# A change to a kernel

A Trainium2 kernel in raw Bass. Each change is traced through the code before it is run; then its result is given, and at the end why.

## The inputs

From the reference program:

~~~python
kernel_name = 'mk_gnn_preln_d4_gnn_r8_d707d7'
~~~

The reference program's inputs, by name, type and shape:

~~~text
x: float32 [12500, 64]
src: int32 [400000]
dst: int32 [400000]
edge_attr_16: float32 [400000, 16]
edge_attr_64: float32 [400000, 64]
edge_type_16: int32 [400000]
edge_weight1: float32 [400000, 1]
L0_gnn_weight: float32 [16, 64, 64]
L1_gnn_M_W: float32 [64, 128]
L1_gnn_M_b: float32 [64]
L1_gnn_U_W: float32 [64, 128]
L1_gnn_U_b: float32 [64]
L2_gnn_weight: float32 [16, 64, 64]
L3_gnn_eps: float32 []
L3_gnn_We: float32 [16, 64]
L3_gnn_be: float32 [64]
L3_gnn_W1: float32 [64, 64]
L3_gnn_b1: float32 [64]
L3_gnn_W2: float32 [64, 64]
L3_gnn_b2: float32 [64]
L3_gnn_gamma: float32 [64]
L3_gnn_beta: float32 [64]
~~~

## The kernel

This version passes the check below. Parts that the changes do not touch are left out, as marked.

~~~python
from contextlib import ExitStack
import concourse.bass as bass
from concourse import mybir
F32 = mybir.dt.float32
BF16 = mybir.dt.bfloat16
I32 = mybir.dt.int32
ALU = mybir.AluOpType
ACT = mybir.ActivationFunctionType
AX = mybir.AxisListType
P = 128
N = 12500
E = 400000
D = 64
R = 16
FE = 16
NB = -(-N // P)
# ... lines 17 to 25 stand in the diff
RING2 = 8
QUADS = -(-((E + NB * (QT * P - 1)) // (QT * P)) // (G // QT * RING2)) * (G // QT * RING2)
GROUPS2 = QUADS * QT // G
SLOTS2 = QUADS * QT * P
EPS = 1e-5
ARENA = 53200
R_GIDX, R_SRC, R_SLOT = 0, 1, 2
R_W, R_DSTL = 3, 4
R_ONE, R_EA, R_SRCL = 5, 6, 22
R_Q = 24
RW = 88
MW = D + 1 + FE
PARTS = 3
ROW = PARTS * MW + 1
SKIP = 1 << 20
# ... lines 41 to 54 stand in the diff
        step(i)
def wait_earlier(engine, semaphore, value):
    if not isinstance(value, int) or value > 0:
        engine.wait_ge(semaphore, value)
class Semaphores:
    def __init__(self, nc):
# ... lines 61 to 68 left out
class Buffers:
    def __init__(self, arena, at=0):
        self.arena, self.at = arena, at
    def take(self, words, dt=F32):
        ap = self.arena[:, self.at:self.at + words]
        self.at += words
        return ap if dt == F32 else ap.bitcast(dt)
def build(nc, a, out):
# ... lines 77 to 83 stand in the diff
        arena = ctx.enter_context(nc.sbuf_tensor("arena", [P, ARENA], F32))
        consts = Buffers(arena)
        iotaf = consts.take(P)
        ident = consts.take(P)
        iotab = consts.take(P // 2, BF16)
        identb = consts.take(P // 2, BF16)
# ... lines 90 to 96 stand in the diff
        b = Buffers(arena, base)
# ... lines 98 to 133 stand in the diff
    tri, nums, nbias = b.take(P), b.take(NB + 1), b.take(NB + 1)
    gd, gs = b.take(NB + 1), b.take(NB + 1)
    cnt, tiles, incl, ti, wide = (b.take(WIDE) for _ in range(5))
    ti = ti.bitcast(I32)
# ... lines 138 to 143 stand in the diff
    qps = psum[:, 2048:2048 + QUADS]
    rect = rec.rearrange("(g p j) w -> g j p w", p=P, j=G)
    quads = rec2.rearrange("(g p j t) w -> g j p (t w)", p=P, t=QT, j=G // QT)
    FULL = E // (G * P)
    FILLS = (GROUPS - FULL) * G + (GROUPS2 - FULL) * (G // QT)
    s_src, s_dst, s_rest, s_iota, s_pad, s_fill, s_filled = (
        sem("r_" + n) for n in ("src", "dst", "rest", "iota", "pad", "fill", "filled"))
    s_v, s_ks, s_kd, s_hist, s_sign, s_cnt, s_pre, s_last, s_tge, s_tps, s_blk = (
        sem("r_" + n) for n in ("v", "ks", "kd", "hist", "sign", "cnt", "pre", "last", "tge", "tps", "blk"))
    k3 = keys.rearrange("p (t k) -> p t k", k=KEYS)
    TC, QC = ([(c, min(512, n - c)) for c in range(0, n, 512)] for n in (TILES, QUADS))
# ... lines 155 to 161 stand in the diff
    with nc.Block() as block:
        @block.sync
        def _(sp):
            sp.dma_start(ints[:, COLS:2 * COLS], a["src"]).then_inc(s_src, 16)
            sp.dma_start(key, a["dst"]).then_inc(s_dst, 16)
# ... lines 167 to 169 left out
            with sp.Fori(FULL, GROUPS) as g:
                for j in range(G):
                    sp.dma_start(rect[bass.ds(g, 1), j:j + 1].rearrange("g j p w -> (g j p) w"), pad).then_inc(s_fill, 16)
            with sp.Fori(FULL, GROUPS2) as g:
                for j in range(G // QT):
                    sp.dma_start(quads[bass.ds(g, 1), j:j + 1].rearrange("g j p w -> (g j p) w"), padq).then_inc(s_fill, 16)
# ... lines 176 to 181 left out
        def _(pool):
            nc.gpsimd.iota(iotaf, [[1, P]], base=0, channel_multiplier=0, allow_small_or_imprecise_dtypes=True).then_inc(s_iota, 1)
            nc.gpsimd.iota(pidx, [[0, 1]], base=0, channel_multiplier=1, allow_small_or_imprecise_dtypes=True).then_inc(s_iota, 1)
            nc.gpsimd.iota(nums, [[1, NB + 1]], base=0, channel_multiplier=0, allow_small_or_imprecise_dtypes=True).then_inc(s_iota, 1)
            nc.gpsimd.iota(tio, [[1, TILES]], base=0, channel_multiplier=0, allow_small_or_imprecise_dtypes=True).then_inc(s_iota, 1)
# ... lines 187 to 219 left out
        def _(dve):
            chain = [0]
            def link(ins):
                chain[0] += 1
                ins.then_inc(s_v, 1)
                dve.wait_ge(s_v, chain[0])
# ... lines 226 to 251 left out
            with dve.Fori(0, DV) as i:
                v.tensor_scalar(eq, k3[:, :, 0], nums[:, bass.ds(i, 1)], None, ALU.is_equal, ALU.add,
                                accum_out=cnt[:, bass.ds(i, 1)]).then_inc(s_hist, 1)
# ... lines 255 to 263 left out
            link(v.tensor_tensor(cnt[:, DV:NB], gd[:, DV:NB], gd[:, DV + 1:NB + 1], ALU.subtract))
            link(v.tensor_tensor(cnt[:, NB:WIDE], gs[:, 0:NB], gs[:, 1:NB + 1], ALU.subtract))
            v.tensor_scalar(cnt[:, DV:WIDE], cnt[:, DV:WIDE], 0.5, None, ALU.mult).then_inc(s_cnt, 1)
            dve.wait_ge(s_pre, 1)
            quantum = (P, QT * P)
            part = [slice(0, NB), slice(NB, WIDE)]
            for k in range(KEYS):
                link(v.tensor_scalar(tiles[:, part[k]], tot[:, part[k]], float(quantum[k] - 1), None, ALU.add))
# ... lines 272 to 285 stand in the diff
            v.tensor_scalar(l2[:, :, 1:2], ti3[:, 0:NB], G - 1, None, ALU.bitwise_and).then_inc(s_last, 1)
            link(v.tensor_scalar(q2[:, :, 0:1], ti3[:, NB:WIDE], (G // QT).bit_length() - 1, None, ALU.arith_shift_right))
            link(v.tensor_scalar(q2[:, :, 1:2], ti3[:, NB:WIDE], G // QT - 1, None, ALU.bitwise_and))
            link(v.tensor_tensor(incl, incl, tiles, ALU.subtract))
            for k in range(KEYS):
                link(v.scalar_tensor_tensor(off[:, part[k]], incl[:, part[k]], float(quantum[k]), pre[:, part[k]], ALU.mult, ALU.add))
            for k in range(KEYS):
                link(v.tensor_tensor(wide[:, part[k]], incl[:, part[k]], ident[:, 0:NB], ALU.mult))
                link(v.tensor_reduce(col[k], wide[:, part[k]], AX.X, ALU.add))
            v.tensor_scalar(qge, tio[:, 0:QUADS], col[1], None, ALU.is_ge).then_inc(s_tge, 1)
            v.tensor_scalar(tge, tio, col[0], None, ALU.is_ge).then_inc(s_tge, 1)
            dve.wait_ge(s_tps, 1)
            v.tensor_scalar(blks, qps, -float(1 + P - NB), float(MW), ALU.add, ALU.mult).then_inc(s_blk, 1)
            for j, (c, w) in enumerate(TC):
                dve.wait_ge(s_tps, j + 2)
# ... lines 301 to 306 stand in the diff
    w0, tb, hb, ht = b.take(R * D), b.take(R * D), b.take(D), b.take(P)
    s_x, s_w0, s_v, s_sum, s_std, s_hb, s_ht, s_hc, s_tm, s_ta, s_tv, s_out = (
        sem("t0_" + n) for n in ("x", "w", "v", "sum", "std", "hb", "t", "tc", "mm", "ca", "cv", "out"))
    ps_h, ps_w = psum[0:D, 1024:1024 + P], psum[:, 1536:1536 + R * D]
    half = R * D // 2
    whole = N // P
    x3 = x.rearrange("p (b f) -> p b f", f=D)
    recs = [b.take(CG * RW) for _ in range(SG)]
# ... lines 315 to 318 left out
    hot = [b.take(CG * WIDE // 2, BF16) for _ in range(3)]
# ... lines 320 to 323 left out
    s_ld = [sem(f"s_ld{g}") for g in range(SG)]
    s_sc, s_q, s_av, s_qv = ([sem(f"s_{n}{g}") for g in range(SG)] for n in ("sc", "q", "av", "qv"))
    s_w, s_z, s_const = (sem("s_" + n) for n in ("w", "z", "const"))
    s_begun = sem("s_begun")
    s_hot, s_run, s_sel, s_red, s_ord, s_quad = (sem("k_" + n) for n in ("hot", "run", "sel", "red", "ord", "quad"))
    psq = [psum[:, 512 * k:512 * k + CG * D] for k in range(2)]
    run = psum[:, 2560:2560 + 2 * WIDE]
    nums = psum[:, 3072:3072 + NB]
# ... lines 332 to 339 left out
    with nc.Block() as block:
        @block.sync
        def _(sp):
# ... lines 343 to 348 left out
            def load(i, g):
                wait_earlier(sp, s_q[g], i)
                wait_earlier(sp, s_av[g], i)
                sp.dma_start(edge[g], edges[bass.ds(i * SG + g, 1)].rearrange("o p w -> (o p) w")).then_inc(s_ld[g], 16)
            def pad_last_quad(i):
                sp.load(at, lasts[0:1, bass.ds(i * 2, 2)])
                group = sp.snap(at[0], min_val=0, max_val=GROUPS2 - 1)
# ... lines 356 to 482 left out
            def link(ins):
                chain[0] += 1
                ins.then_inc(s_v, 1)
                dve.wait_ge(s_v, chain[0])
            def one_hots(m, g):
                keyw = keys[:, bass.ds(m * (CG * KEYS), CG * KEYS)].rearrange("p (t o) -> p t o", o=1).to_broadcast([P, CG * KEYS, NB])
                v.tensor_tensor(buf[g].rearrange("p (t w) -> p t w", w=NB), numsw, keyw, ALU.is_equal).then_inc(s_hot, 1)
            def take(m, g, n):
                dve.wait_ge(s_run, m * TAKES + n + 1)
                if n == 0:
                    wait_earlier(dve, s_red, m - 1)
                w = min(2, CG - 2 * n) * WIDE
                v.tensor_tensor(prod[g][:, 2 * n * WIDE:2 * n * WIDE + w], run[:, 0:w], buf[g][:, 2 * n * WIDE:2 * n * WIDE + w],
                                ALU.mult).then_inc(s_sel, 1)
# ... lines 497 to 572 left out
            def step(i):
                for g in range(SG):
                    pool.wait_ge(s_av[g], i + 1)
                    pool.wait_ge(s_qv[g], i + 1)
                    pool.sem_inc(s_begun)
                    for j in range(CG):
                        nc.gpsimd.indirect_dma_start(rec, bass.IndirectOffsetOnAxis(ap=stage[g][:, j:j + 1], axis=0),
                                                     recs[g][:, j * RW:(j + 1) * RW], None).then_inc(s_sc[g], 16)
# ... lines 581 to 585 left out
def layer_norm(nc, dve, link, s_sum, s_std, n, src, xc, sq, small, relu, blocks=NB):
# ... lines 587 to 590 left out
    wide = lambda t: t.rearrange("p (b o) -> p b o", o=1).to_broadcast([P, NB, D])
# ... lines 592 to 602 left out
def tables_stage(nc, sem, a, name, b, psum, identb, epsc, x, acc, h, how, weight, dest, hparts):
# ... lines 604 to 609 left out
    hb, ht = ([b.take(P, BF16) for _ in range(2)] for _ in range(2))
    tb = [b.take(width) for _ in range(2)]
    s_v, s_sum, s_std, s_h, s_w, s_wp = (sem(f"{name}_{n}") for n in ("v", "sum", "std", "h", "w", "wp"))
    s_hb, s_t, s_tc, s_mm, s_ca, s_cv, s_out = ([sem(f"{name}_{n}{k}") for k in range(2)] for n in ("hb", "t", "tc", "mm", "ca", "cv", "out"))
    s_begun = sem(f"{name}_begun")
    ps_t = [psum[:, 512 * k:512 * k + 2 * P] for k in range(2)]
    ps_m = [psum[:, 1024 + 1024 * k:1024 + 1024 * k + width] for k in range(2)]
    half = min(512, width)
    last_pair = NB // 2 - 1
    with nc.Block() as block:
# ... lines 620 to 624 left out
                def step(i):
                    for k in range(2):
                        sp.wait_ge(s_ca[k], i + 1)
                        if width > 512:
                            sp.wait_ge(s_cv[k], i + 1)
                        sp.dma_start(dest[bass.ds(i * (2 * P) + k * P, P), :], tb[k]).then_inc(s_out[k], 16)
# ... lines 631 to 637 left out
                def step(i):
                    for k in range(2):
                        wait_earlier(pool, s_t[k], i)
                        pool.sem_inc(s_begun)
                        at = i * (2 * PARTS * D) + k * PARTS * D
                        nc.gpsimd.tensor_copy(hb[k][:, 0:PARTS * D], hparts[:, bass.ds(at, PARTS * D)])
                        nc.gpsimd.tensor_copy(hb[k][:, PARTS * D:2 * P], hparts[:, bass.ds(at + 2 * D, D)]).then_inc(s_hb[k], 1)
# ... lines 645 to 650 left out
                def step(i):
                    for k in range(2):
                        act.wait_ge(s_mm[k], i + 1)
                        wait_earlier(act, s_out[k], i * 16)
                        nc.scalar.copy(tb[k][:, 0:half], ps_m[k][:, 0:half]).then_inc(s_ca[k], 1)
                peeled(act, NB // 2, step)
        @block.tensor
        def _(pe):
            def turn(i, k):
                pe.wait_ge(s_hb[k], i + 1)
                wait_earlier(pe, s_tc[k], i)
                nc.tensor.matmul(ps_t[k][:, 0:P], hb[k][:, 0:P], identb, start=True, stop=True)
                nc.tensor.matmul(ps_t[k][:, P:2 * P], hb[k][:, P:2 * P], identb, start=True, stop=True).then_inc(s_t[k], 1)
            def products(i, k):
# ... lines 665 to 669 left out
                for n, (left, right) in enumerate(pairs):
                    for c in range(0, width, half):
                        last = nc.tensor.matmul(ps_m[k][:, c:c + half], left, right[:, c:c + half], start=n == 0, stop=n == len(pairs) - 1)
# ... lines 673 to 675 left out
                def step(i, more=True):
                    turn(i, 1)
                    products(i, 0)
                    if more:
                        turn(i + 1, 0)
                    products(i, 1)
# ... lines 682 to 685 left out
        def _(dve):
            v = nc.vector
            chain = [0]
            def link(ins):
                chain[0] += 1
                ins.then_inc(s_v, 1)
                dve.wait_ge(s_v, chain[0])
# ... lines 693 to 705 left out
            h3, rest = h.rearrange("p (b f) -> p b f", f=D), sq.rearrange("p (b f) -> p b f", f=D)
# ... lines 707 to 712 left out
            def copy_turned(i, k):
                dve.wait_ge(s_t[k], i + 1)
                wait_earlier(dve, s_mm[k], i)
                v.tensor_copy(ht[k], ps_t[k]).then_inc(s_tc[k], 1)
            def copy_product(i, k):
                if width > 512:
                    dve.wait_ge(s_mm[k], i + 1)
                    wait_earlier(dve, s_out[k], i * 16)
                    v.tensor_copy(tb[k][:, half:width], ps_m[k][:, half:width]).then_inc(s_cv[k], 1)
            if width:
                def step(i, more=True):
                    copy_turned(i, 1)
                    copy_product(i, 0)
                    if more:
                        copy_turned(i + 1, 0)
                    copy_product(i, 1)
# ... lines 729 to 762 stand in the diff
                                                     bass.IndirectOffsetOnAxis(ap=idx[:, j, field:field + 1], axis=0)).then_inc(s_g[q], 16)
            peeled(pool, TURNS, step)
            step(TURNS, REST)
# ... lines 766 to 817 stand in the diff
            step(TURNS, REST, ahead=False)
            add_group(TURNS, REST - 1)
# ... lines 820 to 845 stand in the diff
    uw, ub = b.take(D), b.take(D)
    cat, ct = ([b.take(P) for _ in range(2)] for _ in range(2))
    pos = [b.take(D) for _ in range(2)]
    s_w, s_cat, s_t, s_ct, s_mm, s_b, s_x = (sem(f"u_{n}") for n in ("w", "cat", "t", "ct", "mm", "b", "x"))
    ps_t = [psum[:, 512 * k:512 * k + P] for k in range(2)]
    ps_m = [psum[:, 1024 + 512 * k:1024 + 512 * k + D] for k in range(2)]
    with nc.Block() as block:
        @block.sync
        def _(sp):
            sp.dma_start(uw, a["uw"]).then_inc(s_w, 16)
            sp.dma_start(ub, a["ub"].to_broadcast([P, D])).then_inc(s_w, 16)
        @block.scalar
        def _(act):
            def step(i):
                for k in range(2):
                    wait_earlier(act, s_t, i * 2 + k)
                    nc.scalar.copy(cat[k][:, 0:D], h[:, bass.ds(i * (2 * D) + k * D, D)])
                    nc.scalar.copy(cat[k][:, D:P], acc[:, bass.ds(i * (2 * D) + k * D, D)]).then_inc(s_cat, 1)
                    act.wait_ge(s_t, i * 2 + (k + 1))
                    wait_earlier(act, s_mm, i * 2 + k)
                    nc.scalar.copy(ct[k], ps_t[k]).then_inc(s_ct, 1)
            peeled(act, NB // 2, step)
        @block.tensor
        def _(pe):
            pe.wait_ge(s_w, 32)
            def step(i):
                for k in range(2):
                    pe.wait_ge(s_cat, i * 2 + (k + 1))
                    nc.tensor.transpose(ps_t[k], cat[k], ident).then_inc(s_t, 1)
                    pe.wait_ge(s_ct, i * 2 + (k + 1))
                    wait_earlier(pe, s_b, i * 2 + k)
                    nc.tensor.matmul(ps_m[k], ct[k], uw, start=True, stop=True).then_inc(s_mm, 1)
            peeled(pe, NB // 2, step)
        @block.vector
        def _(dve):
            v = nc.vector
            dve.wait_ge(s_w, 32)
            def step(i):
                for k in range(2):
                    xb = x[:, bass.ds(i * (2 * D) + k * D, D)]
                    dve.wait_ge(s_mm, i * 2 + (k + 1))
                    wait_earlier(dve, s_x, i * 2 + k)
                    v.tensor_tensor(pos[k], ps_m[k], ub, ALU.add).then_inc(s_b, 1)
# ... lines 889 to 1005 stand in the diff
    s_ld, s_place, s_hot, s_mm = ([sem(f"c_{n}{q}") for q in range(RING2)] for n in ("ld", "place", "hot", "mm"))
    s_add = sem("c_add")
    rec2g = rec2.rearrange("(g p j) w -> g p (j w)", p=P, j=G)
    GQ = G // QT
    ps = [[psum[:, 512 * (GQ * q + u):512 * (GQ * q + u) + MW] for u in range(GQ)] for q in range(RING)]
    with nc.Block() as block:
        @block.sync
        def _(sp):
            def step(i):
                for q in range(RING2):
                    wait_earlier(sp, s_mm[q], i)
                    sp.dma_start(rows[q], rec2g[bass.ds(i * RING2 + q, 1)].rearrange("o p w -> (o p) w")).then_inc(s_ld[q], 16)
            peeled(sp, GROUPS2 // RING2, step)
        @block.vector
        def _(dve):
            v = nc.vector
            regs = [dve.alloc_register(f"c_at{j}") for j in range(RING2 * GQ)]
            v.memset(acc2, 0.0).then_inc(s_add, 1)
            def add_group(i, q):
                if q == 0:
                    dve.load(regs, blks[0:1, bass.ds(i * (RING2 * GQ), RING2 * GQ)])
                ats = [dve.snap(regs[q * GQ + u], min_val=0, max_val=(NB - 1) * MW) for u in range(GQ)]
                dve.wait_ge(s_mm[q], i + 1)
                for u in range(GQ):
                    block_sum = acc2[:, bass.ds(ats[u], MW)]
                    dve.wait_ge(s_add, i * (RING2 * GQ) + (q * GQ + u + 1))
                    v.tensor_tensor(block_sum, block_sum, ps[q % RING][u], ALU.add).then_inc(s_add, 1)
            def step(i):
                for q in range(RING2):
                    dve.wait_ge(s_place[q], i + 1)
                    wait_earlier(dve, s_mm[q], i)
                    for j in range(G):
                        last = v.tensor_scalar(hot[q][:, j * P:(j + 1) * P], iotab, place[q][:, j:j + 1], None, ALU.is_equal)
# ... lines 1039 to 1048 left out
            def step(i):
                for q in range(RING2):
                    act.wait_ge(s_ld[q], i * 16 + 16)
                    wait_earlier(act, s_hot[q], i)
                    nc.scalar.copy(place[q].rearrange("p (j o) -> p j o", o=1),
                                   rows[q].rearrange("p (j w) -> p j w", w=ROW)[:, :, ROW - 1:ROW]).then_inc(s_place[q], 1)
            peeled(act, GROUPS2 // RING2, step)
        @block.tensor
        def _(pe):
            def step(i):
                for q in range(RING2):
                    pe.wait_ge(s_hot[q], i + 1)
                    wait_earlier(pe, s_add, i * (RING2 * GQ) + ((q - RING + 1) * GQ + 1))
                    for j in range(G):
                        for k in range(PARTS):
                            at = j * ROW + k * MW
                            last = nc.tensor.matmul(ps[q % RING][j // QT], hot[q][:, j * P:(j + 1) * P], rows[q][:, at:at + MW],
# ... lines 1066 to 1068 left out
def last_stage(nc, sem, a, b, psum, ident, epsc, x, acc, h, acc2, out):
    sq = b.take(NB * D)
    small = [b.take(NB) for _ in range(3)]
    web, w1, w2, b1, b2, gam, bet, ep = b.take(D), b.take(P), b.take(D), b.take(1), b.take(D), b.take(D), b.take(D), b.take(1)
# ... lines 1073 to 1076 left out
    s_w, s_v, s_m, s_s, s_st, s_a, s_ht, s_u, s_ut, s_o, s_ob, s_sum, s_std, s_x, s_out = (sem("z_" + n) for n in names)
# ... lines 1078 to 1101 left out
            def link(ins):
                chain[0] += 1
                ins.then_inc(s_v, 1)
                dve.wait_ge(s_v, chain[0])
# ... lines 1106 to 1186 left out
    groups = COLS // CG
# ... lines 1188 to 1215 left out
~~~

## The check

Each version is built for the chip and then run in the instruction-level simulator with its race detector on. The run must end, and the outputs must be finite and agree with the reference within bounds. A version can fail by a data race, a semaphore race, a deadlock, NaN or inf, wrong values, a read of memory that it has not written, or a refusal by the build. The simulator fills memory that was never written with NaN and refuses most reads of bytes that still belong to an earlier tile.

## Change 1, to the kernel above

~~~diff
--- before.py
+++ after.py
@@ -17,9 +17,8 @@
 COLS = E // P
 G = 8
 RING = 4
-TILES = -(-((E + NB * (P - 1)) // P) // (G * RING)) * G * RING
+TILES = -(-(E // P + NB) // (G * RING)) * G * RING
 GROUPS = TILES // G
-ITERS = GROUPS // RING
 SLOTS = TILES * P
 NPAD = NB * P
 QT = 4
@@ -41,14 +40,13 @@
 CG = 5
 SG = 5
 SIT = COLS // (CG * SG)
-RG = 6
 AHEAD = 2
 KEYS = 2
 EQ = 3 * P
 EW = EQ + CG * FE
 WIDE = KEYS * NB
 DV = 86
-SPARE = -(-NB // G)
+RS = 8
 def peeled(engine, count, step):
     step(0)
     with engine.Fori(1, count) as i:
@@ -77,7 +75,7 @@
     ctx = ExitStack()
     with ctx:
         sem = Semaphores(nc)
-        rec = nc.dram_tensor("rec", (SLOTS + SPARE * G * P, RW), F32).ap()
+        rec = nc.dram_tensor("rec", (SLOTS, RW), F32).ap()
         rec2 = nc.dram_tensor("rec2", (SLOTS2, ROW), BF16).ap()
         table = nc.dram_tensor("table", (NPAD, R * D), F32).ap()
         ptable = nc.dram_tensor("ptable", (NPAD, D), F32).ap()
@@ -90,7 +88,8 @@
         ones = consts.take(P)
         pidx = consts.take(1)
         epsc = consts.take(1)
-        blkd = consts.take(TILES, I32)
+        offd = consts.take(TILES, I32)
+        grpd = consts.take(GROUPS, I32)
         blks = consts.take(QUADS, I32)
         base = consts.at
         psum = ctx.enter_context(nc.psum_tensor("psum", [P, 4096], F32))
@@ -98,36 +97,38 @@
         ints, flts, srcl = b.take(2 * COLS, I32), b.take(2 * COLS), b.take(COLS)
         keys, off, padq = b.take(COLS, BF16), b.take(WIDE), b.take(QT * ROW // 2, BF16)
         lasts = b.take(2 * NB, I32)
-        starts_stage(nc, sem, a, Buffers(arena, b.at), psum, iotaf, ident, iotab, identb, ones, pidx, epsc, blkd, blks,
+        starts_stage(nc, sem, a, Buffers(arena, b.at), psum, iotaf, ident, iotab, identb, ones, pidx, epsc, offd, grpd, blks,
                      ints, flts, srcl, keys, off, padq, lasts, rec, rec2)
         sem.end_stage()
         x = arena[:, ARENA - NB * D:ARENA]
         record_stage(nc, sem, a, b, psum, iotaf, ident, identb, epsc, ints, flts, srcl, keys, off, padq, lasts, x, rec, rec2, table)
         sem.end_stage()
         b = Buffers(arena, base)
-        acc, h = b.take(NB * D), b.take(NB * D)
+        acc, h = b.take((NB + G - 1) * D), b.take(NB * D)
+        sums = acc[:, 0:NB * D]
+        reach = arena[:, b.at:b.at + (NB + G - 1) * PARTS * D // 2].bitcast(BF16)
         shared = b.take(NB * PARTS * D // 2)
         hparts, acc2 = shared.bitcast(BF16), shared[:, 0:NB * MW]
-        gather_layer(nc, sem, "g0", Buffers(arena, b.at), psum, iotaf, blkd, acc, rec, table, R_GIDX, True, False)
+        gather_layer(nc, sem, "g0", Buffers(arena, b.at), psum, iotaf, identb, offd, grpd, acc, rec, table, R_GIDX, True, False)
         sem.end_stage()
-        tables_stage(nc, sem, a, "t1", Buffers(arena, b.at), psum, identb, epsc, x, acc, h, "relu", a["mh"], ptable, hparts)
+        tables_stage(nc, sem, a, "t1", Buffers(arena, b.at), psum, identb, epsc, x, sums, h, "relu", a["mh"], ptable, hparts)
         sem.end_stage()
-        gather_layer(nc, sem, "g1", Buffers(arena, b.at), psum, iotaf, blkd, acc, rec, ptable, R_SRC, False, True)
+        gather_layer(nc, sem, "g1", Buffers(arena, b.at), psum, iotaf, identb, offd, grpd, acc, rec, ptable, R_SRC, False, True)
         sem.end_stage()
-        update_stage(nc, sem, a, Buffers(arena, b.at), psum, ident, x, acc, h)
+        update_stage(nc, sem, a, Buffers(arena, b.at), psum, ident, x, sums, h)
         sem.end_stage()
-        tables_stage(nc, sem, a, "t2", Buffers(arena, b.at), psum, identb, epsc, x, acc, h, None, a["w2"], table, hparts)
+        tables_stage(nc, sem, a, "t2", Buffers(arena, b.at), psum, identb, epsc, x, sums, h, None, a["w2"], table, hparts)
         sem.end_stage()
-        gather_layer(nc, sem, "g2", Buffers(arena, b.at), psum, iotaf, blkd, acc, rec, table, R_GIDX, False, False)
+        gather_layer(nc, sem, "g2", Buffers(arena, b.at), psum, iotaf, identb, offd, grpd, acc, rec, table, R_GIDX, False, False)
         sem.end_stage()
-        tables_stage(nc, sem, a, "t3", Buffers(arena, b.at), psum, identb, epsc, x, acc, h, "add", None, None, hparts)
+        tables_stage(nc, sem, a, "t3", Buffers(arena, b.at), psum, identb, epsc, x, sums, h, "add", None, None, hparts)
         sem.end_stage()
-        scatter_messages(nc, sem, Buffers(arena, b.at), psum, iotab, identb, blkd, hparts, rec, rec2)
+        scatter_messages(nc, sem, Buffers(arena, b.at), psum, iotaf, identb, offd, grpd, reach, rec, rec2)
         sem.end_stage()
         source_sums(nc, sem, Buffers(arena, b.at), psum, iotab, blks, acc2, rec2)
         sem.end_stage()
-        last_stage(nc, sem, a, Buffers(arena, b.at), psum, ident, epsc, x, acc, h, acc2, out)
-def starts_stage(nc, sem, a, b, psum, iotaf, ident, iotab, identb, ones, pidx, epsc, blkd, blks,
+        last_stage(nc, sem, a, Buffers(arena, b.at), psum, ident, epsc, x, sums, h, acc2, out)
+def starts_stage(nc, sem, a, b, psum, iotaf, ident, iotab, identb, ones, pidx, epsc, offd, grpd, blks,
                  ints, flts, srcl, keys, off, padq, lasts, rec, rec2):
     key, tmp = b.take(COLS, I32), b.take(COLS, I32)
     eq, junk = (b.take(COLS // 2 + 1, BF16)[:, 0:COLS] for _ in range(2))
@@ -138,6 +139,7 @@
     col = [b.take(1) for _ in range(KEYS)]
     tio, tge, qge = b.take(TILES), b.take(TILES), b.take(QUADS)
     pad, last = b.take(RW), b.take(2 * NB, I32)
+    blkd = b.take(TILES, I32)
     assert b.at <= ARENA
     pre, tot = psum[:, 0:WIDE], psum[:, 512:512 + WIDE]
     tps = [psum[:, 1024 + 512 * k:1536 + 512 * k] for k in range(2)]
@@ -155,7 +157,7 @@
     def pad_last_tiles(engine, lo, hi, at):
         with engine.Fori(lo, hi) as i:
             engine.load(at, last[0:1, bass.ds(i * 2, 2)])
-            group = engine.snap(at[0], min_val=0, max_val=GROUPS + SPARE - 1)
+            group = engine.snap(at[0], min_val=0, max_val=GROUPS - 1)
             place = engine.snap(at[1], min_val=0, max_val=G - 1)
             tile = rect[bass.ds(group, 1), bass.ds(place, 1)].rearrange("g j p w -> (g j p) w")
             engine.dma_start(tile, pad).then_inc(s_filled, 16)
@@ -272,14 +274,11 @@
             link(v.tensor_copy(ti, tiles))
             for k in range(KEYS):
                 link(v.tensor_scalar(ti[:, part[k]], ti[:, part[k]], quantum[k].bit_length() - 1, None, ALU.arith_shift_right))
+            link(v.tensor_scalar(ti[:, 0:NB], ti[:, 0:NB], 1, None, ALU.max))
             link(v.tensor_copy(tiles, ti))
             for k in range(KEYS):
                 link(v.tensor_tensor_scan(incl[:, part[k]], tiles[:, part[k]], tiles[:, part[k]], 0.0, ALU.add, ALU.max))
-            link(v.tensor_scalar(ti[:, NB:WIDE], incl[:, NB:WIDE], -1.0, 0.0, ALU.add, ALU.max))
-            link(v.tensor_scalar(wide[:, 0:NB], tiles[:, 0:NB], 0.0, None, ALU.is_equal))
-            link(v.scalar_tensor_tensor(wide[:, NB:WIDE], incl[:, 0:NB], -1.0, nums[:, 0:NB], ALU.mult, ALU.add))
-            link(v.scalar_tensor_tensor(wide[:, 0:NB], wide[:, NB:WIDE], float(TILES + 1), wide[:, 0:NB], ALU.add, ALU.mult))
-            link(v.scalar_tensor_tensor(ti[:, 0:NB], incl[:, 0:NB], -1.0, wide[:, 0:NB], ALU.add, ALU.add))
+            link(v.tensor_scalar(ti, incl, -1.0, 0.0, ALU.add, ALU.max))
             ti3 = ti.rearrange("p (b o) -> p b o", o=1)
             l2, q2 = (t.rearrange("p (b o) -> p b o", o=2) for t in (last, lasts))
             link(v.tensor_scalar(l2[:, :, 0:1], ti3[:, 0:NB], G.bit_length() - 1, None, ALU.arith_shift_right))
@@ -301,6 +300,10 @@
                 v.tensor_scalar(blkd[:, c:c + w], tps[j % 2][:, 0:w], -float(1 + P - NB), float(D),
                                 ALU.add, ALU.mult).then_inc(s_blk, 1)
             dve.wait_ge(s_blk, len(TC) + 1)
+            blk3, off3 = (t.rearrange("p (g j) -> p g j", j=G) for t in (blkd, offd))
+            firsts = blk3[:, :, 0:1]
+            v.tensor_copy(grpd.rearrange("p (g o) -> p g o", o=1), firsts)
+            link(v.tensor_tensor(off3, blk3, firsts.to_broadcast([P, GROUPS, G]), ALU.subtract))
 def record_stage(nc, sem, a, b, psum, iotaf, ident, identb, epsc, ints, flts, srcl, keys, off, padq, lasts, x, rec, rec2, table):
     h, sq = b.take(NB * D), b.take(NB * D)
     small = [b.take(NB) for _ in range(3)]
@@ -729,34 +732,35 @@
                 copy_turned(0, 0)
                 peeled(dve, last_pair, step)
                 step(last_pair, False)
-def gather_layer(nc, sem, name, b, psum, iotaf, blkd, acc, rec, table, field, weighted, relu_q):
-    recs, rows, hot = ([b.take(G * n) for _ in range(RG)] for n in (RW, D, P))
-    s_ld, s_g, s_hot, s_mm, s_sum, s_msg = ([sem(f"{name}_{n}{q}") for q in range(RG)] for n in ("ld", "g", "hot", "mm", "sum", "msg"))
-    s_add = [sem(f"{name}_add{j}") for j in range(G)]
-    s_zero, s_begun = sem(f"{name}_zero"), sem(f"{name}_begun")
+def gather_layer(nc, sem, name, b, psum, iotaf, identb, offd, grpd, acc, rec, table, field, weighted, relu_q):
+    ring = 5 if weighted else 7
+    recs, rows, hot = ([b.take(G * n) for _ in range(ring)] for n in (RW, D, P))
+    zeros = b.take(G * D // 2, BF16)
+    s_ld, s_g = ([sem(f"{name}_{n}{q}") for q in range(ring)] for n in ("ld", "g"))
+    s_const, s_begun, s_is, s_hot, s_mm, s_add, s_sum, s_msg = (
+        sem(f"{name}_{n}") for n in ("const", "begun", "is", "hot", "mm", "add", "sum", "msg"))
     recg = rec.rearrange("(g p j) w -> g p (j w)", p=P, j=G)
     tab = table if table.shape[1] == D else table.rearrange("n (r f) -> (n r) f", f=D)
-    ps = [psum[:, 512 * q:512 * (q + 1)] for q in range(RG)]
-    TURNS, REST = GROUPS // RG, GROUPS % RG
+    ps = [psum[:, 512 * q:512 * (q + 1)] for q in range(ring)]
+    iotap = psum[:, 512 * ring:512 * ring + P]
+    iotas = iotap.rearrange("p (o w) -> p o w", o=1).to_broadcast([P, G, P])
+    same = psum[:, 3072:3072 + G * P]
+    TURNS, REST = GROUPS // ring, GROUPS % ring
     with nc.Block() as block:
         @block.sync
         def _(sp):
-            def step(i, groups=RG):
+            def step(i, groups=ring):
                 for q in range(groups):
-                    wait_earlier(sp, s_g[q], i * (16 * G))
-                    wait_earlier(sp, s_hot[q], i)
-                    if relu_q:
-                        wait_earlier(sp, s_sum[q], i)
-                    sp.dma_start(recs[q], recg[bass.ds(i * RG + q, 1)].rearrange("o p w -> (o p) w")).then_inc(s_ld[q], 16)
+                    wait_earlier(sp, s_mm, (i - 1) * ring + (q + 1))
+                    sp.dma_start(recs[q], recg[bass.ds(i * ring + q, 1)].rearrange("o p w -> (o p) w")).then_inc(s_ld[q], 16)
             peeled(sp, TURNS, step)
             step(TURNS, REST)
         @block.gpsimd
         def _(pool):
-            def step(i, groups=RG):
+            def step(i, groups=ring):
                 for q in range(groups):
                     idx = recs[q].bitcast(I32).rearrange("p (j w) -> p j w", w=RW)
                     pool.wait_ge(s_ld[q], i * 16 + 16)
-                    wait_earlier(pool, s_mm[q], i)
                     pool.sem_inc(s_begun)
                     for j in range(G):
                         nc.gpsimd.indirect_dma_start(rows[q][:, j * D:(j + 1) * D], None, tab,
@@ -766,52 +770,49 @@
         @block.vector
         def _(dve):
             v = nc.vector
-            regs = [dve.alloc_register(f"{name}_at{j}") for j in range(G)]
-            v.memset(acc, 0.0).then_inc(s_zero, 1)
-            dve.wait_ge(s_zero, 1)
+            regs = [dve.alloc_register(f"{name}_at{q}") for q in range(ring)]
+            v.tensor_copy(iotap, iotaf).then_inc(s_const, 1)
+            v.memset(zeros, 0.0).then_inc(s_const, 1)
+            v.memset(acc, 0.0).then_inc(s_const, 1)
+            dve.wait_ge(s_const, 3)
             def one_hots(i, q):
                 r = recs[q].rearrange("p (j w) -> p j w", w=RW)
+                lanes = r[:, :, R_DSTL:R_DSTL + 1].to_broadcast([P, G, P])
+                ones = hot[q].rearrange("p (j w) -> p j w", w=P)
                 dve.wait_ge(s_ld[q], i * 16 + 16)
-                wait_earlier(dve, s_mm[q], i)
-                for j in range(G):
-                    last = v.tensor_scalar(hot[q][:, j * P:(j + 1) * P], iotaf, r[:, j, R_DSTL:R_DSTL + 1],
-                                           r[:, j, R_W:R_W + 1] if weighted else None,
-                                           ALU.is_equal, *([ALU.mult] if weighted else []))
-                last.then_inc(s_hot[q], 1)
+                if weighted:
+                    n = i * ring + q
+                    wait_earlier(dve, s_hot, n)
+                    same3 = same.rearrange("p (j w) -> p j w", w=P)
+                    v.tensor_tensor(same3, iotas, lanes, ALU.is_equal).then_inc(s_is, 1)
+                    dve.wait_ge(s_is, n + 1)
+                    v.tensor_tensor(ones, same3, r[:, :, R_W:R_W + 1].to_broadcast([P, G, P]), ALU.mult).then_inc(s_hot, 1)
+                else:
+                    v.tensor_tensor(ones, iotas, lanes, ALU.is_equal).then_inc(s_hot, 1)
             def add_group(i, q):
-                dve.load(regs, blkd[0:1, bass.ds(i * (RG * G) + q * G, G)])
-                ats = [dve.snap(reg, min_val=0, max_val=(NB - 1) * D) for reg in regs]
-                dve.wait_ge(s_mm[q], i + 1)
-                n = i * RG + q
-                if not isinstance(n, int):
-                    n = dve.snap(n, min_val=1, max_val=GROUPS)
-                for j in range(G):
-                    block_sum = acc[:, bass.ds(ats[j], D)]
-                    if j == 0:
-                        wait_earlier(dve, s_add[G - 1], n)
-                    elif j == 1:
-                        n1 = n + 1
-                        if not isinstance(n1, int):
-                            n1 = dve.snap(n1, min_val=1, max_val=GROUPS)
-                        dve.wait_ge(s_add[0], n1)
-                    else:
-                        dve.wait_ge(s_add[j - 1], n1)
-                    v.tensor_tensor(block_sum, block_sum, ps[q][:, j * D:(j + 1) * D], ALU.add).then_inc(s_add[j], 1)
+                n = i * ring + q
+                at = dve.snap(regs[q], min_val=0, max_val=(NB - 1) * D)
+                sums = acc[:, bass.ds(at, G * D)]
+                dve.wait_ge(s_mm, n + 1)
+                wait_earlier(dve, s_add, n)
+                v.tensor_tensor(sums, sums, ps[q], ALU.add).then_inc(s_add, 1)
             def add_terms(i, q):
                 r = recs[q].rearrange("p (j w) -> p j w", w=RW)
                 mine = rows[q].rearrange("p (j f) -> p j f", f=D)
                 dve.wait_ge(s_g[q], i * (16 * G) + 16 * G)
-                v.tensor_tensor(mine, mine, r[:, :, R_Q:RW], ALU.add).then_inc(s_sum[q], 1)
-            def step(i, groups=RG, ahead=True):
+                v.tensor_tensor(mine, mine, r[:, :, R_Q:RW], ALU.add).then_inc(s_sum, 1)
+            def step(i, groups=ring, ahead=True):
                 for q in range(groups):
                     if ahead:
-                        one_hots(i + (q + AHEAD) // RG, (q + AHEAD) % RG)
+                        one_hots(i + (q + AHEAD) // ring, (q + AHEAD) % ring)
                     if relu_q:
                         add_terms(i, q)
                     if q:
                         add_group(i, q - 1)
                     elif not isinstance(i, int) or i:
-                        add_group(i - 1, RG - 1)
+                        add_group(i - 1, ring - 1)
+                    if q == 0:
+                        dve.load(regs[0:groups], grpd[0:1, bass.ds(i * ring, groups)])
             for q in range(AHEAD):
                 one_hots(0, q)
             peeled(dve, TURNS, step)
@@ -820,26 +821,31 @@
         @block.scalar
         def _(act):
             if relu_q:
-                def step(i, groups=RG):
+                def step(i, groups=ring):
                     for q in range(groups):
-                        act.wait_ge(s_sum[q], i + 1)
-                        nc.scalar.activation(rows[q], rows[q], ACT.Relu).then_inc(s_msg[q], 1)
+                        act.wait_ge(s_sum, i * ring + (q + 1))
+                        nc.scalar.activation(rows[q], rows[q], ACT.Relu).then_inc(s_msg, 1)
                 peeled(act, TURNS, step)
                 step(TURNS, REST)
         @block.tensor
         def _(pe):
-            def step(i, groups=RG):
+            regs = [pe.alloc_register(f"{name}_in{j}") for j in range(G)]
+            pe.wait_ge(s_const, 3)
+            def step(i, groups=ring):
                 for q in range(groups):
-                    pe.wait_ge(s_hot[q], i + 1)
+                    pe.load(regs, offd[0:1, bass.ds(i * (ring * G) + q * G, G)])
+                    ats = [pe.snap(reg, min_val=0, max_val=(G - 1) * D) for reg in regs]
+                    wait_earlier(pe, s_add, (i - 1) * ring + (q + 1))
+                    nc.tensor.matmul(ps[q], identb, zeros, start=True, stop=False)
+                    pe.wait_ge(s_hot, i * ring + (q + 1))
                     if relu_q:
-                        pe.wait_ge(s_msg[q], i + 1)
+                        pe.wait_ge(s_msg, i * ring + (q + 1))
                     else:
                         pe.wait_ge(s_g[q], i * (16 * G) + 16 * G)
-                    wait_earlier(pe, s_add[G - 1], (i - 1) * RG + (q + 1))
                     for j in range(G):
-                        last = nc.tensor.matmul(ps[q][:, j * D:(j + 1) * D], hot[q][:, j * P:(j + 1) * P],
-                                                rows[q][:, j * D:(j + 1) * D], start=True, stop=True)
-                    last.then_inc(s_mm[q], 1)
+                        last = nc.tensor.matmul(ps[q][:, bass.ds(ats[j], D)], hot[q][:, j * P:(j + 1) * P],
+                                                rows[q][:, j * D:(j + 1) * D], start=False, stop=j == G - 1)
+                    last.then_inc(s_mm, 1)
             peeled(pe, TURNS, step)
             step(TURNS, REST)
 def update_stage(nc, sem, a, b, psum, ident, x, acc, h):
@@ -889,117 +895,126 @@
                     dve.wait_ge(s_b, i * 2 + (k + 1))
                     v.scalar_tensor_tensor(xb, pos[k], 0.0, xb, ALU.max, ALU.add).then_inc(s_x, 1)
             peeled(dve, NB // 2, step)
-def scatter_messages(nc, sem, b, psum, iotab, identb, blkd, hparts, rec, rec2):
-    recs = [b.take(G * RW) for _ in range(RING)]
-    rows, hot = ([b.take(G * n // 2, BF16) for _ in range(RING)] for n in (ROW, P))
+def scatter_messages(nc, sem, b, psum, iotaf, identb, offd, grpd, hparts, rec, rec2):
     HW = PARTS * D
-    hb, hot_t = ([b.take(G * n // 2, BF16) for _ in range(2)] for n in (HW, P))
-    rest = b.take(G * (1 + FE))
-    slots = [b.take(G, I32) for _ in range(RING)]
-    s_e = sem("m_e")
-    s_ld, s_sc, s_hot, s_hb, s_t, s_tc, s_mm, s_r, s_f = (
-        [sem(f"m_{n}{q}") for q in range(RING)] for n in ("ld", "sc", "hot", "hb", "t", "tc", "mm", "r", "f"))
-    s_begun = sem("m_begun")
+    TERM = 1 + FE
+    recs = [b.take(G * RW) for _ in range(RS)]
+    rows, hot = ([b.take(G * n // 2, BF16) for _ in range(RS)] for n in (ROW, P))
+    left = [b.take(G * TERM) for _ in range(RS)]
+    hot_t = [b.take(G * P // 2, BF16) for _ in range(2)]
+    s_ld, s_sc = ([sem(f"m_{n}{q}") for q in range(RS)] for n in ("ld", "sc"))
+    s_const, s_begun, s_hot, s_left, s_t, s_tc, s_mm, s_r, s_f = (
+        sem(f"m_{n}") for n in ("const", "begun", "hot", "left", "t", "tc", "mm", "r", "f"))
     recg = rec.rearrange("(g p j) w -> g p (j w)", p=P, j=G)
     ps_t = [psum[:, 512 * k:512 * (k + 1)].bitcast(BF16) for k in range(2)]
-    ps_m = [psum[:, 1024 + 512 * k:1024 + 512 * k + 2 * HW] for k in range(G // 2)]
-    def parts(q):
-        return rows[q].rearrange("p (j w) -> p j w", w=ROW)[:, :, 0:PARTS * MW].rearrange("p j (k w) -> p j k w", w=MW)
+    ps_m = psum[:, 1024:1024 + G * 256]
+    iotap = psum[:, 3072:3072 + P]
+    iotas = iotap.rearrange("p (o w) -> p o w", o=1).to_broadcast([P, G, P])
+    TURNS, REST = GROUPS // RS, GROUPS % RS
+    rowj = [t.rearrange("p (j w) -> p j w", w=ROW) for t in rows]
+    leftj = [t.rearrange("p (j f) -> p j f", f=TERM) for t in left]
+    def upper(words, w):
+        return words.bitcast(BF16).rearrange("p (j w h) -> p j w h", w=w, h=2)[:, :, :, 1]
     with nc.Block() as block:
         @block.sync
         def _(sp):
-            def step(i):
-                for q in range(RING):
-                    wait_earlier(sp, s_hot[q], i)
-                    wait_earlier(sp, s_f[q], i)
-                    wait_earlier(sp, s_r[q], i)
-                    sp.dma_start(recs[q], recg[bass.ds(i * RING + q, 1)].rearrange("o p w -> (o p) w")).then_inc(s_ld[q], 16)
-            peeled(sp, ITERS, step)
+            def step(i, groups=RS):
+                for q in range(groups):
+                    wait_earlier(sp, s_sc[q], i * (16 * G))
+                    sp.dma_start(recs[q], recg[bass.ds(i * RS + q, 1)].rearrange("o p w -> (o p) w")).then_inc(s_ld[q], 16)
+            peeled(sp, TURNS, step)
+            step(TURNS, REST)
         @block.gpsimd
         def _(pool):
-            def step(i):
-                for q in range(RING):
-                    pool.wait_ge(s_r[q], i + 1)
-                    pool.wait_ge(s_f[q], i + 1)
+            def step(i, groups=RS):
+                for q in range(groups):
+                    idx = recs[q].bitcast(I32).rearrange("p (j w) -> p j w", w=RW)
+                    pool.wait_ge(s_r, i * RS + (q + 1))
+                    pool.wait_ge(s_f, i * RS + (q + 1))
                     pool.sem_inc(s_begun)
                     for j in range(G):
-                        nc.gpsimd.indirect_dma_start(rec2, bass.IndirectOffsetOnAxis(ap=slots[q][:, j:j + 1], axis=0),
+                        nc.gpsimd.indirect_dma_start(rec2, bass.IndirectOffsetOnAxis(ap=idx[:, j, R_SLOT:R_SLOT + 1], axis=0),
                                                      rows[q][:, j * ROW:(j + 1) * ROW], None,
                                                      bounds_check=SLOTS2 - 1, oob_is_err=False).then_inc(s_sc[q], 16)
-            peeled(pool, ITERS, step)
-            for q in range(RING):
-                pool.wait_ge(s_sc[q], ITERS * 16 * G)
+            peeled(pool, TURNS, step)
+            step(TURNS, REST)
+            for q in range(RS):
+                pool.wait_ge(s_sc[q], (TURNS + (q < REST)) * 16 * G)
         @block.vector
         def _(dve):
             v = nc.vector
+            v.tensor_copy(iotap, iotaf).then_inc(s_const, 1)
+            dve.wait_ge(s_const, 1)
+            def one_hots(i, q):
+                r = recs[q].rearrange("p (j w) -> p j w", w=RW)
+                terms = r[:, :, R_ONE:R_ONE + TERM]
+                dve.wait_ge(s_ld[q], i * 16 + 16)
+                v.tensor_tensor(hot[q].rearrange("p (j w) -> p j w", w=P), iotas,
+                                r[:, :, R_DSTL:R_DSTL + 1].to_broadcast([P, G, P]), ALU.is_equal).then_inc(s_hot, 1)
+                v.tensor_tensor(leftj[q], terms, upper(recs[q], RW)[:, :, R_ONE:R_ONE + TERM], ALU.subtract).then_inc(s_left, 1)
+                dve.wait_ge(s_left, i * RS + (q + 1))
+                v.tensor_tensor(rowj[q][:, :, D:MW], leftj[q], upper(left[q], TERM), ALU.subtract)
             def take_group(i, q):
-                dve.wait_ge(s_mm[q], i + 1)
-                wait_earlier(dve, s_sc[q], i * (16 * G))
-                for k in range(G // 2):
-                    v.tensor_copy(parts(q)[:, 2 * k:2 * k + 2, :, 0:D],
-                                  ps_m[k].rearrange("p (j k f) -> p j k f", k=PARTS, f=D))
-                r = recs[q].bitcast(I32).rearrange("p (j w) -> p j w", w=RW)
-                v.tensor_copy(slots[q].rearrange("p (j o) -> p j o", o=1), r[:, :, R_SLOT:R_SLOT + 1]).then_inc(s_r[q], 1)
-            def step(i):
-                for q in range(RING):
-                    r = recs[q].rearrange("p (j w) -> p j w", w=RW)
-                    dve.wait_ge(s_ld[q], i * 16 + 16)
-                    wait_earlier(dve, s_t[q], i)
-                    for j in range(G):
-                        last = v.tensor_scalar(hot[q][:, j * P:(j + 1) * P], iotab, r[:, j, R_DSTL:R_DSTL + 1], None, ALU.is_equal)
-                    last.then_inc(s_hot[q], 1)
-                    wait_earlier(dve, s_sc[q], i * (16 * G))
-                    e, left = r[:, :, R_ONE:R_ONE + 1 + FE], rest.rearrange("p (j f) -> p j f", f=1 + FE)
-                    part = [parts(q)[:, :, k, D:MW] for k in range(PARTS)]
-                    wait_earlier(dve, s_e, i * (4 * RING) + 4 * q)
-                    v.tensor_copy(part[0], e).then_inc(s_e, 1)
-                    dve.wait_ge(s_e, i * (4 * RING) + (4 * q + 1))
-                    v.tensor_tensor(left, e, part[0], ALU.subtract).then_inc(s_e, 1)
-                    dve.wait_ge(s_e, i * (4 * RING) + (4 * q + 2))
-                    v.tensor_copy(part[1], left).then_inc(s_e, 1)
-                    dve.wait_ge(s_e, i * (4 * RING) + (4 * q + 3))
-                    v.tensor_tensor(part[2], left, part[1], ALU.subtract).then_inc(s_e, 1)
-                    if q:
-                        take_group(i, q - 1)
-                    elif not isinstance(i, int):
-                        take_group(i - 1, RING - 1)
-            peeled(dve, ITERS, step)
-            take_group(ITERS - 1, RING - 1)
+                dve.wait_ge(s_mm, i * RS + (q + 1))
+                v.tensor_copy(rowj[q][:, :, 0:PARTS * MW].rearrange("p j (k w) -> p j k w", w=MW)[:, :, :, 0:D],
+                              ps_m.rearrange("p (j k f) -> p j k f", k=4, f=D)[:, :, 0:PARTS, :]).then_inc(s_r, 1)
+            def step(i, groups=RS, ahead=True):
+                for q in range(groups):
+                    if ahead:
+                        one_hots(i + (q + AHEAD) // RS, (q + AHEAD) % RS)
+                    take_group(i, q)
+            for q in range(AHEAD):
+                one_hots(0, q)
+            peeled(dve, TURNS, step)
+            for q in range(REST):
+                if q + AHEAD < REST:
+                    one_hots(TURNS, q + AHEAD)
+                take_group(TURNS, q)
         @block.scalar
         def _(act):
-            regs = [act.alloc_register(f"m_at{j}") for j in range(G)]
-            def step(i):
-                for q in range(RING):
-                    r = recs[q].rearrange("p (j w) -> p j w", w=RW)
-                    act.load(regs, blkd[0:1, bass.ds(i * (RING * G) + q * G, G)])
-                    wait_earlier(act, s_mm[(q + 2) % RING], i + q // 2)
-                    for j in range(G):
-                        at = act.snap(regs[j], min_val=0, max_val=(NB - 1) * D)
-                        last = nc.scalar.copy(hb[q % 2][:, j * HW:(j + 1) * HW], hparts[:, bass.ds(at * PARTS, HW)])
-                    last.then_inc(s_hb[q], 1)
+            def step(i, groups=RS):
+                for q in range(groups):
+                    n = i * RS + q
                     act.wait_ge(s_ld[q], i * 16 + 16)
-                    wait_earlier(act, s_sc[q], i * (16 * G))
-                    nc.scalar.copy(rows[q].rearrange("p (j w) -> p j w", w=ROW)[:, :, ROW - 1:ROW], r[:, :, R_SRCL:R_SRCL + 1]).then_inc(s_f[q], 1)
-                    act.wait_ge(s_t[q], i + 1)
-                    nc.scalar.copy(hot_t[q % 2], ps_t[q % 2]).then_inc(s_tc[q], 1)
-            peeled(act, ITERS, step)
+                    nc.scalar.copy(rowj[q][:, :, 2 * MW + D:ROW], upper(recs[q], RW)[:, :, R_ONE:R_SRCL + 1])
+                    act.wait_ge(s_left, n + 1)
+                    nc.scalar.copy(rowj[q][:, :, MW + D:2 * MW], upper(left[q], TERM)).then_inc(s_f, 1)
+                    act.wait_ge(s_t, n + 1)
+                    wait_earlier(act, s_mm, n - 1)
+                    nc.scalar.copy(hot_t[q % 2], ps_t[q % 2]).then_inc(s_tc, 1)
+            peeled(act, TURNS, step)
+            step(TURNS, REST)
         @block.tensor
         def _(pe):
-            def step(i):
-                for q in range(RING):
-                    pe.wait_ge(s_hot[q], i + 1)
-                    wait_earlier(pe, s_tc[(q + 2) % RING], i + q // 2)
-                    for j in range(G):
-                        last = nc.tensor.transpose(ps_t[q % 2][:, j * P:(j + 1) * P], hot[q][:, j * P:(j + 1) * P], identb)
-                    last.then_inc(s_t[q], 1)
-                    pe.wait_ge(s_tc[q], i + 1)
-                    pe.wait_ge(s_hb[q], i + 1)
-                    wait_earlier(pe, s_r[(q - 1) % RING], i + min(q, 1))
-                    for j in range(G):
-                        last = nc.tensor.matmul(ps_m[j // 2][:, j % 2 * HW:(j % 2 + 1) * HW], hot_t[q % 2][:, j * P:(j + 1) * P],
-                                                hb[q % 2][:, j * HW:(j + 1) * HW], start=True, stop=True)
-                    last.then_inc(s_mm[q], 1)
-            peeled(pe, ITERS, step)
+            regs = [pe.alloc_register(f"m_in{j}") for j in range(G)]
+            first = pe.alloc_register("m_at")
+            def turn(i, q):
+                n = i * RS + q
+                pe.wait_ge(s_hot, n + 1)
+                wait_earlier(pe, s_tc, n - 1)
+                for j in range(G):
+                    last = nc.tensor.transpose(ps_t[q % 2][:, j * P:(j + 1) * P], hot[q][:, j * P:(j + 1) * P], identb)
+                last.then_inc(s_t, 1)
+            def take(i, q):
+                n = i * RS + q
+                pe.load(regs, offd[0:1, bass.ds(i * (RS * G) + q * G, G)])
+                pe.load([first], grpd[0:1, bass.ds(n, 1)])
+                at0 = pe.snap(first, min_val=0, max_val=(NB - 1) * D)
+                ats = [pe.snap(at0 + pe.snap(reg, min_val=0, max_val=(G - 1) * D), min_val=0, max_val=(NB - 1) * D) for reg in regs]
+                pe.wait_ge(s_tc, n + 1)
+                wait_earlier(pe, s_r, n)
+                for j in range(G):
+                    last = nc.tensor.matmul(ps_m[:, j * 256:j * 256 + HW], hot_t[q % 2][:, j * P:(j + 1) * P],
+                                            hparts[:, bass.ds(ats[j] * PARTS, HW)], start=True, stop=True)
+                last.then_inc(s_mm, 1)
+            def step(i, groups=RS, ahead=True):
+                for q in range(groups):
+                    if ahead or q + 1 < groups:
+                        turn(i + (q + 1) // RS, (q + 1) % RS)
+                    take(i, q)
+            turn(0, 0)
+            peeled(pe, TURNS, step)
+            step(TURNS, REST, ahead=False)
 def source_sums(nc, sem, b, psum, iotab, blks, acc2, rec2):
     rows, hot = ([b.take(G * n // 2, BF16) for _ in range(RING2)] for n in (ROW, P))
     place = [b.take(G) for _ in range(RING2)]
~~~

### Trace

1. The diff, hunk by hunk.
 - Constants: `TILES` gets a new formula, `ITERS`, `RG` and `SPARE` go, and `RS = 8` comes.
 - `build`: `rec` loses its spare rows. `blkd` becomes `offd` and `grpd`. `acc` grows by seven blocks, and `sums` and `reach` are new views.
 - `starts_stage`: `blkd` becomes scratch, the group bound in `pad_last_tiles` shrinks, every block gets at least one tile, and `offd` and `grpd` are computed.
 - `gather_layer`: ring of 5 or 7, counting semaphores `s_hot`, `s_mm`, `s_add`, a zeroing matmul per bank, shifted accumulating matmuls, and one wide add per group.
 - `scatter_messages`: ring of 8, messages selected straight from `hparts`, and its own remainder code.

2. Sizes. `NB` is ceil(12500/128) = 98 and `E // P` is 3125. 3223 rounds up to 101·32, so `TILES` = 3232 and `GROUPS` = 404. The old formula also gives 3232. Are forced tiles for empty blocks covered? max(1, ceil(c/128)) ≤ floor(c/128)+1, and summed over the blocks that is at most 3125+98 = 3223, so they fit.

3. `starts_stage`. `link(v.tensor_scalar(ti[:, 0:NB], ti[:, 0:NB], 1, None, ALU.max))` runs before `tiles` is rewritten, and each operation there is linked. Every block now starts at a distinct tile, so the block index rises by at most one per tile. Within a group of eight, `offd` is therefore 0 to 7·64 = 448, and 448+64 = 512 words fit one bank. The tail tiles take block 97. `grpd` and `offd` read `blkd` after `dve.wait_ge(s_blk, len(TC) + 1)`, which counts `blks` plus the seven pieces of `TC`. The last tile's group is at most 403, which matches `GROUPS - 1`. No fault shows here.

4. Space for the main layers. The constants end at 514 words; with `offd` 3232, `grpd` 404 and `blks` 880 the base is 5030. `acc` is 105·64 = 6720 (to 11750), `h` 6272 (to 18022), `shared` 9408 (to 27430). `x` starts at 53200−6272 = 46928. A gather with ring 7 takes 7·8·(88+64+128) = 15680 plus 256 and ends at 43366, below `x`. The widest add ends at 97·64+512 = 6720, exactly the end of `acc`.

5. PSUM in the gather. With ring 5, banks 0-4 hold `ps`, bank 5 `iotap` and banks 6-7 `same`. With ring 7, banks 0-6 hold `ps` and bank 7 `iotap`; `same` is unused because `weighted` is false. The Trainium skill's PSUM page says a VectorE instruction may take at most one tensor input from PSUM. `v.tensor_tensor(same3, iotas, lanes, ALU.is_equal)` takes `iotas` from PSUM and `lanes` from SBUF, and the multiply takes `same3` from PSUM and the weights from SBUF. Both are legal.

6. Accumulation. `nc.tensor.matmul(ps[q], identb, zeros, start=True, stop=False)` clears the bank's bits and writes zeros over all 512 columns, which sets every bit. The eight later matmuls with `start=False` then add, two tiles of the same block included. `zeros` is ready by `pe.wait_ge(s_const, 3)`. Bank reuse waits with `wait_earlier(pe, s_add, (i - 1) * ring + (q + 1))`, which is the add of group n−ring.

7. The removed wait in `one_hots`: can `hot[q]` be overwritten too early? During group m the Vector queue makes the one-hots for m+2. The previous trip ran `add_group` for m−2, which waited `s_mm` ≥ m−1. The old reader is group m−3 with ring 5 or m−5 with ring 7, so it has finished. `recs[q]` reloads after the matmul of group n−ring, which itself waited for the one-hots and for the gather or the message. `same` is reused only after `wait_earlier(dve, s_hot, n)`. These orders hold.

8. The registers of `add_group`: at `q == 0` the group of the previous turn uses `regs[ring - 1]` before `dve.load(regs[0:groups], ...)` replaces it, so no stale offset is used.

9. The remainder. The first layer, g0, is weighted: ring = 5, `TURNS` = 80, `REST` = 4. Before the change `RG` was 6, with `TURNS` 67 and `REST` 2. The tail lines between the two hunks are unchanged: `step(TURNS, REST, ahead=False)` and `add_group(TURNS, REST - 1)`. Do all groups still get one-hots? `one_hots` is called twice before the loop, for groups 0 and 1. Turn 0 then makes groups 2 to 6, a middle turn i makes 5i+2 to 5i+6, and the last full turn, 79, makes 397 to 401. In the final step `ahead` is false, so `if ahead:` skips every call. The total is 2+400 = 402 one-hots, for groups 0 to 401. Before the change the total was 2+67·6 = 404, because `REST` equalled `AHEAD`; that equality is now lost.

10. The PE in g0's last step. For q=0 it waits `s_hot` ≥ 401 and for q=1 ≥ 402; both are met. For q=2, `pe.wait_ge(s_hot, i * ring + (q + 1))` asks for 403. Only `one_hots` increments `s_hot`, at most to 402. So the matmuls of group 402 never issue and `s_mm` stays at 402.

11. The Vector engine at that point: at q=0 it adds group 399, at q=1 group 400, and at q=2 group 401 with `s_mm` ≥ 402, which is met. At q=3 it adds group 402 and waits `s_mm` ≥ 403, which never comes. PE and Vector both stand, on every schedule. Layers g1 and g2 have the same gap: ring 7, `TURNS` 57, `REST` 5, one-hots up to 401 against 404 needed.

12. `scatter_messages` handles its own remainder: 404 = 50·8+4, and `if q + AHEAD < REST:` makes groups 402 and 403. Its space is 8·(704+976+512+136) = 18624 plus `hot_t` 1024, which is 19648 words from 27430, ending at 47078. That passes 46928 by 150 words, so `hot_t[1]` overlaps the first columns of `x`. `last_stage` receives `x`, but the lines that would read it are left out, so whether values suffer stays open. `reach` runs to 28102, into `recs[0]`, but the real selections end at block 97, inside `shared`.

13. Weighing. The overlap with `x` lies in a later stage and rests partly on unseen lines. The missing one-hots stop the first gather layer whatever the data or timing, before any output is written. Nothing printed shows an earlier race or an illegal operand. The forecast is a hang in g0, with the PE waiting for `s_hot` 403 while it stands at 402.

Verdict before the run: it deadlocks (chance of passing: 3 in 100).

### Result

The version deadlocked.

~~~text
DeadlockException: Deadlock detected!
simulate(): machine quiescent with 5 timeline(s) still parked — deadlock:
  The program has branches, so an instruction said to be still to come may never run.
  Core 0: PE is stuck at I-4328 (EventSemaphore, just before kernel.py:846): g0_hot (Sem113) is 402 and must be >= 403. Everything found on this core that adds to it has run; DVE I-3293 (TensorTensor, kernel.py:789) is the last in program order.
  Core 0: DVE is stuck at I-3344 (EventSemaphore, just before kernel.py:798): g0_mm (Sem114) is 402 and must be >= 403. PE I-4384 (Matmult, kernel.py:846) would add 1, but comes 16 instructions after I-4328, where PE is stuck; 1 more instruction would add to it.
  Core 0: SP is stuck at I-4474 (EventSemaphore, just after kernel.py:755): barrier_Pool_Activation_PE_DVE_SP_release (Sem97) is 0 and must be >= 1. PL I-4477 (EventSemaphore, just before kernel.py:64) would add 4, but comes 1 instruction after I-4476, where PL is stuck; 18 more instructions would add to it.
  Core 0: PL is stuck at I-4476 (EventSemaphore, just before kernel.py:64): barrier_Pool_Activation_PE_DVE_SP_gather (Sem96) is 2 and must be >= 4. ACT I-4480 (Drain, just before kernel.py:652) would add 1, but comes 1 instruction after I-4468, where ACT is stuck; 73 more instructions would add to it.
  Core 0: ACT is stuck at I-4468 (EventSemaphore): barrier_Pool_Activation_PE_DVE_SP_release (Sem97) is 0 and must be >= 1. PL I-4477 (EventSemaphore, just before kernel.py:64) would add 4, but comes 1 instruction after I-4476, where PL is stuck; 18 more instructions would add to it.
~~~

## Trying a fix

Steps 9 to 11 found this: PE waits at `g0_hot` 403 with 402 posted, and DVE at `g0_mm` 403, because `if ahead:` drops groups 402 and 403. A repair must make exactly the tail's missing one-hots. Step 12's separate overlap with `x` is mended by a smaller, even `RS`.

~~~diff
--- before.py
+++ after.py
@@ -47,5 +47,5 @@
 WIDE = KEYS * NB
 DV = 86
-RS = 8
+RS = 6
 def peeled(engine, count, step):
     step(0)
@@ -804,5 +804,5 @@
             def step(i, groups=ring, ahead=True):
                 for q in range(groups):
-                    if ahead:
+                    if ahead or q + AHEAD < groups:
                         one_hots(i + (q + AHEAD) // ring, (q + AHEAD) % ring)
                     if relu_q:
~~~

The tail now makes two more one-hots in g0 and three in g1 and g2, so all reach 404 and no group beyond 403 is asked for. With `RS` 6 the scatter has 67 turns and 2 left over, keeps its parity over two banks, and ends at 27430 + 14992 = 42422, below `x` at 46928. The later stages have not yet run in this version, so a hidden fault in the rewritten scatter or its space is the main risk. Chance of passing: 82 in 100.

The patched version passed the check.

The patched version ended and passed, which confirms that the added tail one-hots cure the hang; it was not run on a chip. Harm from the overlap with `x` is unproven. The `RS = 6` hunk gives up two of the scatter's eight ring slots. A separate tail loop over `REST`, as in `scatter_messages`, would also supply the one-hots.

## Why change 1 failed

The rule is plain counting in the code: a wait needs increments that add up to its value. The tail call also stood in the passing kernel. There `RG` was 6 and 67 turns left `REST` 2, equal to `AHEAD`, so skipping the look-ahead dropped nothing. A chip would hang too, since no instruction can supply the missing increment (not run).

The trace in hindsight. The forecast was right. Step 9 decided it by counting one-hots against groups, and steps 10 and 11 gave the values that the message prints for PE and DVE.

One statement is false. Step 10: "the matmuls of group 402 never issue". The zeroing matmul, `nc.tensor.matmul(ps[q], identb, zeros, start=True, stop=False)`, stands before the `s_hot` wait and needs only `s_add` ≥ 398, so it issues; only the eight accumulating matmuls do not.

Step 12's overlap recounts correctly: 47078 against 46928, 150 words. The deadlock came before that stage, so the first result does not test it, and its effect rested on left-out lines. The patched version lacks it, since its scatter buffers end at 42422.

To carry over. When a ring's length changes in a loop that prepares work ahead, recount turns and remainder and check that the tail still prepares every group. Where every full turn prepares its whole look-ahead, a tail that skips it leaves groups unprepared if the remainder is larger than the look-ahead; if the remainder is smaller, the last full turn asks for groups that do not exist.
